# A change to a kernel

A Trainium2 kernel in raw Bass. Each change is traced through the code before it is run; then its result is given, and at the end why.

## The kernel

This version passes the check below. Parts that the changes do not touch are left out, as marked.

~~~python
import concourse.bass as bass
from concourse import mybir
from contextlib import ExitStack
B, D, H, HD = 4, 256, 16, 16
P = 128
G = D // P
TB = 128
CH = 32
NC = TB // CH
N = B * TB
KC = 4
HIST = KC - 1
E, EG, TOPG, TOPK, SCALING = 32, 4, 2, 8, 2.5
EI = 128
SHARED = 2
NS = 16
QB = 32
TILE = 256
EW = 2 * G * EI + D
F32, I32 = mybir.dt.float32, mybir.dt.int32
ALU, ACT, AX = mybir.AluOpType, mybir.ActivationFunctionType, mybir.AxisListType
STEP_MAGIC = 1.5 * 2.0 ** 20
TAKEN = -3.0e38
LOG_EXP = "natural_log_exp_and_others"
TILE_BANKS = {"T": (0,), "GU": (1, 2, 3), "YT": (4,)}
LAG = 2
class Ring:
    def __init__(self, full, empty):
        self.full, self.empty = full, empty
        self.used, self.place, self.turn = [0] * len(full), {}, {}
    def take(self, name, i, banks):
        turn = self.turn.get(banks, 0)
        bank = banks[turn % len(banks)]
        self.turn[banks] = turn + 1
        self.place[name, i] = bank, self.used[bank]
        self.used[bank] += 1
        return self.place[name, i]
    def filled(self, engine, name, i):
        bank, use = self.place[name, i]
        engine.wait_ge(self.full[bank], use + 1)
        return bank
    def emptied(self, engine, name, i):
        bank, use = self.place[name, i]
        engine.wait_ge(self.empty[bank], use + 1)
class Steps:
    def __init__(self, sem):
        self.sem, self.n = sem, 0
    def did(self, instruction):
        instruction.then_inc(self.sem, 1)
        self.n += 1
    def wait(self, engine, back=0):
        engine.wait_ge(self.sem, self.n - back)
def stages(j, NB):
    on = {s: j + ahead for s, ahead in (("A", 2), ("B", 1), ("C", 0), ("P", -1)) if 0 <= j + ahead < NB}
    if "P" in on and (on["P"] + 1) % (NB // 2) == 0:
        on["H"] = on["P"] // (NB // 2)
    return on
def network_kernel(nc, x, wproj, wo, wdelta, wb_state, wgate, wc_state, wshared, wexp, wquant, sel,
                   ident, heads, mean, drow, brow, gbrow, convw, onorm, alog, bdelta, lower, out):
    T = x.shape[1]
# ... lines 61 to 67 stand in the diff
    NQ = -(-NTH // P)
    ROWS = E * CAP + E * TILE
# ... lines 70 to 75 stand in the diff
            return ctx.enter_context(nc.sbuf_tensor(name, shape, dt))
        def sb1(name, shape, dt=F32):
            return first.enter_context(nc.sbuf_tensor(name, shape, dt))
        def sem(name):
            return ctx.enter_context(nc.semaphore(name))
        identity = sb("identity", [P, P])
        w_quant = sb("w_quant", [P, G, D])
        one_col = sb("one_col", [P, 1])
        zero_col = sb("zero_col", [P, 1])
        eps_col = sb("eps_col", [P, 1])
        eps5_col = sb("eps5_col", [P, 1])
        least_col = sb("least_col", [P, 1])
        less_col = sb("less_col", [P, 1])
# ... lines 89 to 95 stand in the diff
        ones_all = sb("ones_all", [P, P])
        macc = sb("macc", [P, NC + 1, E])
        ecap1 = sb("ecap1", [P, E])
        tile_no = sb("tile_no", [P, NQ])
        tab = sb("tab", [P, HALVES, P], I32)
        ztab = sb("ztab", [P, HALVES, E], I32)
        cnt = sb("cnt", [P, E])
        cnt_i = sb("cnt_i", [P, E], I32)
        ntile = sb("ntile", [P, E])
        t_incl = sb("t_incl", [P, E])
        cmp_t = sb("cmp_t", [P, NQ, E])
        mul_t = sb("mul_t", [P, NQ, E])
        tab_f = sb("tab_f", [P, 2, 4])
        zeros = sb("zeros", [P, 2 * D])
        w_delta = sb("w_delta", [P, G, D])
        w_bs = sb("w_bs", [P, G, 2 * NS])
        w_cs = sb("w_cs", [P, D])
        d_diag = sb("d_diag", [P, G, P])
        bias_row = sb("bias_row", [1, 2 * D])
        ones_mean = sb("ones_mean", [P, 2 * NS])
        b_delta = sb("b_delta", [P, G])
        qs = sb("qs", [P, NC * D // QB, 3])
        w_proj = sb1("w_proj", [P, G, 4, D])
        w_o = sb1("w_o", [P, G, D])
        w_gate = sb1("w_gate", [P, G, E])
        w_shared = sb1("w_shared", [P, SHARED, EW])
        ones_head = sb1("ones_head", [P, P])
        gbias_row = sb1("gbias_row", [P, E])
        conv_w = sb1("conv_w", [P, 3, G, KC])
        o_norm = sb1("o_norm", [P, 1])
        lower_tri = sb1("lower_tri", [P, EG, EG])
        eye = sb1("eye", [P, CH])
        caps = sb1("caps", [P, E])
        m_strict = sb1("m_strict", [P, CH])
        m_incl = sb1("m_incl", [P, CH])
        s_mask = sb1("s_mask", [P, 2 * HD])
        par = sb1("par", [P, 2])
        upto = sb1("upto", [P, P])
        before = sb1("before", [P, P])
        x_in = sb1("x_in", [P, NC, D])
        x_res = sb1("x_res", [P, NC, D])
        sq = sb1("sq", [P, 2 * G, N])
        xn = sq[:, 0:G, :].rearrange("p g (c d) -> p (g c) d", d=D)
        xT = sq[:, G:2 * G, :]
        raw = sb1("raw", [P, 3 * G, B, HIST + TB])
        conv = sb1("conv", [P, 3 * G, N])
        beta = sb1("beta", [P, G, N])
        nq = sb1("nq", [P, 2, 2, G, N])
        kne = sb1("kne", [P, 2, G, N])
        kt = sb1("kt", [P, 2, G, B, NC, 2 * HD])
        bv = sb1("bv", [P, 2, G, B, NC, 2 * HD])
        a_c = sb1("a_c", [P, CH, 2 * H])
        tu = sb1("tu", [P, 2, CH, CH])
        tmp = sb1("tmp", [P, 2 * 240])
        tt = sb1("tt", [P, 2, CH, 2 * H])
        pt = sb1("pt", [P, 2, NC, H, CH])
        r_sb = sb1("r_sb", [P, D])
        u_sb = sb1("u_sb", [P, D])
        s_sb = sb1("s_sb", [P, G, B, 2 * HD])
        o = sb1("o", [P, 2, G, NC, B, 2 * HD])
        sq_o = sb1("sq_o", [P, NC * D])
        oT = sb1("oT", [P, G, N])
        o_rs = sb1("o_rs", [P, NC * H])
        xn_r = sb1("xn_r", [P, NR, NC, D])
        xT1 = sb1("xT1", [P, G, N])
        h_s = sb1("h_s", [P, SHARED, N])
        stats, mv, std, off = ({ph: sb1(f"{name}_{ph}", [P, NC] + tail) for ph in ("pre", "route")}
                               for name, tail in (("stats", [6]), ("mv", [2]), ("std", []), ("off", [])))
        scores = sb1("scores", [P, NC, E])
        choice = sb1("choice", [P, NC, E])
        top_g = sb1("top_g", [P, NC, EG, 8])
        gsum = sb1("gsum", [P, NC, EG])
        cmp1 = sb1("cmp1", [P, NC, EG, EG])
        cmp2 = sb1("cmp2", [P, NC, EG, EG])
        gmask = sb1("gmask", [P, NC, EG])
        top8 = sb1("top8", [P, NC, 8])
        left = sb1("left", [P, NC, E])
        wsum = sb1("wsum", [P, NC])
        gw = sb1("gw", [P, NC, E])
        took = sb1("took", [P, NC, E])
        posv = sb1("posv", [P, NC, E])
        qa0, qb0, qc0 = kne[:, 0, 0, :], kne[:, 0, 1, :], kne[:, 1, 0, :]
        silu_s = sq_o[:, 0:N]
        oh1 = sq_o[:].rearrange("p (c k e) -> p c k e", c=NC, k=TOPK)
        first.close()
        NX, NW, NY, NX3, NH = 6, 6, 4, 4, 3
        SL = -(-(NTH + LAG - 30) // (HB - 2))
        xt = sb("xt", [P, NX, 2, D])
        wr = sb("wr", [P, NW, EW])
        xT2 = sb("xT2", [P, NH, G, TILE])
        sg2 = sb("sg2", [P, NH, TILE])
        h2 = sb("h2", [P, NH, TILE])
# ... lines 188 to 193 stand in the diff
        xa = sb("xa", [P, NC, D])
        xq = sb("xq", [P, NC, D])
        xT3 = sb("xT3", [P, G, N])
        sq3 = sb("sq3", [P, 2 * G, N])
        d_all = sb("d_all", [P, TB])
        d_a = sb("d_a", [P, TB])
        d_bx = sb("d_bx", [P, TB])
        hs = sb("hs", [P, TB])
        h_last = sb("h_last", [P, 1])
        qb = sb("qb", [P, NC * D])
        qc = sb("qc", [P, NC * D])
        quantT = sb("quantT", [P, G, N])
        for ph in ("tail", "quant"):
            for room, name, tail in ((stats, "stats", [6]), (mv, "mv", [2]), (std, "std", []), (off, "off", [])):
                room[ph] = sb(f"{name}_{ph}", [P, NC] + tail)
        ps = ctx.enter_context(nc.psum_tensor("ps", [P, 8, 512], F32))
        ST, AP, RU, QP = 3, 4, 6, 7
        s_const = sem("s_const")
        s_x = sem("s_x")
        s_xres = sem("s_xres")
        s_x1st = sem("s_x1st")
        s_xf = [sem(f"s_xf{n}") for n in range(8)]
        s_xe = [sem(f"s_xe{n}") for n in range(8)]
        ring = Ring(s_xf, s_xe)
        PHASES = ("pre", "route", "tail", "quant")
        s_var, s_ln, s_std, s_off, s_xn = ({ph: sem(f"{name}_{ph}") for ph in PHASES}
                                           for name in ("s_var", "s_ln", "s_std", "s_off", "s_xn"))
        s_init = sem("s_init")
        s_aneg = sem("s_aneg")
        s_ready = sem("s_ready")
        s_wqp = sem("s_wqp")
        s_wq = sem("s_wq")
        s_hist = sem("s_hist")
        s_conv = sem("s_conv")
        s_silu = sem("s_silu")
        s_sq = sem("s_sq")
        s_n2s = sem("s_n2s")
        s_nln = sem("s_nln")
        s_norm = sem("s_norm")
        s_kn = sem("s_kn")
        s_prod = sem("s_prod")
        s_kne = sem("s_kne")
        s_ap = sem("s_ap")
        s_apf = sem("s_apf")
        s_tt = sem("s_tt")
        s_r = sem("s_r")
        s_qs = sem("s_qs")
        s_kt = sem("s_kt")
        s_bv = sem("s_bv")
        s_oT = sem("s_oT")
        s_rev = sem("s_rev")
        s_tr = sem("s_tr")
        s_uev = sem("s_uev")
        s_ku = sem("s_ku")
        s_pu = sem("s_pu")
        s_sev = sem("s_sev")
        s_oev = sem("s_oev")
        s_osq = sem("s_osq")
        s_ored = sem("s_ored")
        s_oln = sem("s_oln")
        s_orn = sem("s_orn")
        s_on = sem("s_on")
        s_took = sem("s_took")
# ... lines 257 to 263 stand in the diff
        s_ztab = sem("s_ztab")
        s_zero = sem("s_zero")
        s_ends = [sem(f"s_ends{h}") for h in range(HALVES)]
        s_xt = [sem(f"s_xt{n}") for n in range(NX)]
        s_wr = [sem(f"s_wr{n}") for n in range(NW)]
        s_2s = sem("s_2s")
        s_ys = [sem(f"s_ys{n}") for n in range(NY)]
        s_x3 = [sem(f"s_x3{n}") for n in range(NX3)]
        s_yg = [sem(f"s_yg{n}") for n in range(2)]
        s_comb = sem("s_comb")
        s_spi = sem("s_spi")
        s_sp = sem("s_sp")
        s_da = sem("s_da")
        s_hs = sem("s_hs")
        s_store = sem("s_store")
        s_d3, s_dq = sem("s_d3"), sem("s_dq")
        constants = ((qa0.rearrange("p (o d) -> p o d", d=D), wquant), (identity[:], ident), (a_log[:], alog),
                     (o_norm[:], onorm), (w_proj[:], wproj), (conv_w[:], convw), (ones_head[:], heads),
                     (w_o[:], wo), (w_gate[:], wgate), (gbias_row[:], gbrow), (lower_tri[:], lower),
                     (w_shared[:], wshared), (w_delta[:], wdelta), (w_bs[:], wb_state),
                     (d_diag[:].rearrange("p k d -> p (k d)"), drow), (bias_row[:, 0:D], brow[0:1, :]),
                     (bias_row[:, D:2 * D], brow[0:1, :]),
                     (ones_mean[:], mean), (b_delta[:], bdelta))
        constants += tuple((w_cs[32 * b:32 * b + 32, :], wc_state[32 * b:32 * b + 32, b * D:(b + 1) * D])
# ... lines 288 to 294 stand in the diff
        def by_quadrant(dram, sbuf):
            for b in range(B):
                yield dram[b].rearrange("(c t) d -> t c d", t=CH), sbuf[quad(b)]
        @block.tensor
        def _(pe):
            pe.wait_ge(s_const, ALL_CONST)
            pe.wait_ge(s_ready, 1)
            for g in range(G):
                for n in range(G):
                    last = pe.transpose(ps[:, g, n * P:(n + 1) * P],
                                        qa0[:, n * D + g * P:n * D + (g + 1) * P], identity[:])
                last.then_inc(s_wqp, 1)
            pe.wait_ge(s_wq, 2)
            pe.matmul(ps[:, ST, 0:D], identity[:], zeros[:, 0:D], start=True, stop=True)
            def into(name, i):
                bank, use = ring.take(name, i, TILE_BANKS.get(name, banks))
                if use:
                    pe.wait_ge(s_xe[bank], use)
                return bank
            def done(last, bank):
                last.then_inc(s_xf[bank], 1)
            banks = (0, 1, 2)
            def turn_rows(name, i, src, *gs):
                for g in gs or range(G):
                    bank = into(f"{name}{g}", i)
                    for c in range(NC):
                        last = pe.transpose(ps[:, bank, c * P:(c + 1) * P], src[:, c, g * P:(g + 1) * P],
                                            identity[:])
                    done(last, bank)
            def pairs(i, c):
                pe.wait_ge(s_kne, 2 * (i + 1))
                pe.wait_ge(s_prod, i + 1)
                pe.wait_ge(s_apf, NC * i + c)
                for b in range(B):
                    for e in range(2):
                        for g in range(G):
                            at = slice(b * TB + c * CH, b * TB + (c + 1) * CH)
                            for q in range(4):
                                last = pe.matmul(ps[quad(q), AP + g, b * 128 + e * 64:b * 128 + e * 64 + 64],
                                                 kne[quad(q), e, g, at], nq[quad(q), i % 2, :, g, at],
                                                 start=True, stop=True)
                last.then_inc(s_ap, 1)
            def from_state(j, c):
                n = NC * j + c
                pe.wait_ge(s_prod, j + 1)
                pe.wait_ge(s_sev, n + 1)
                if n:
                    pe.wait_ge(s_uev, n)
                    pe.wait_ge(s_oev, n)
                for kind, bank in ((0, RU), (1, QP)):
                    for g in range(G):
                        for b in range(B):
                            for q in range(4):
                                last = pe.matmul(ps[quad(q), bank, 32 * (4 * g + b):32 * (4 * g + b) + 32],
                                                 nq[quad(q), j % 2, kind, g, b * TB + c * CH:b * TB + (c + 1) * CH],
                                                 s_sb[quad(q), g, b, :], start=kind == 0 or (g == 0 and b == 0),
                                                 stop=kind == 0, skip_group_check=kind == 1)
                    if kind == 0:
# ... lines 353 to 386 left out
            def input_turn(i, g):
                pe.wait_ge(s_xn["pre"], i + 1)
# ... lines 389 to 413 left out
            def route_turn(p, g):
                pe.wait_ge(s_xn["route"], p + 1)
                turn_rows("RT", p, xn_r[:, p % NR], g)
# ... lines 417 to 457 left out
            for j in range(-2, NB + 1):
                on = stages(j, NB)
                a, b_, p = on.get("A"), on.get("B"), on.get("P")
                A, Bs, C, Ps = a is not None, b_ is not None, "C" in on, p is not None
# ... lines 462 to 469 left out
                if Ps:
# ... lines 471 to 481 left out
                if Ps:
# ... lines 483 to 494 left out
                if Ps:
# ... lines 496 to 500 left out
                if Ps:
# ... lines 502 to 504 left out
                if Ps:
# ... lines 506 to 511 left out
                if Ps:
# ... lines 513 to 515 left out
                if Ps:
# ... lines 517 to 536 left out
                if Ps:
# ... lines 538 to 541 left out
                if Ps:
# ... lines 543 to 588 left out
            pe.wait_ge(s_tab, HALVES)
# ... lines 590 to 592 left out
            def delta_turns(i):
                pe.wait_ge(s_xn["tail"], i + 1)
# ... lines 595 to 622 left out
            def quant_turns(i):
                pe.wait_ge(s_xn["quant"], i + 1)
# ... lines 625 to 665 left out
            for i in range(NB):
                if i == HB - 2:
# ... lines 668 to 683 left out
                    slots(2)
                    deltas(i + 1)
                    slots(1)
                    inputs(i + 1)
                    slots(2)
                    means(i + 1)
                slots(SL - 15)
            quant_turns(NB - 1)
            quant_rows(NB - 1, 0, 1)
        @block.sync
        def _(sp):
            for dst, src in constants:
                sp.dma_start(dst, src).then_inc(s_const, 16)
            def load_x(i):
                if i:
                    sp.wait_ge(s_xn["pre"], i)
                for src, dst in by_quadrant(x[:, i * TB:(i + 1) * TB, :], x_in):
                    sp.dma_start(dst, src).then_inc(s_x, 16)
            def load_res(i):
                if i:
                    sp.wait_ge(s_x1, i)
                    sp.dma_start(x1s[i - 1], x_res[:].rearrange("p c d -> p (c d)")).then_inc(s_x1st, 16)
                    sp.wait_ge(s_x1st, 16 * i)
                if i < NB:
                    for src, dst in by_quadrant(x[:, i * TB:(i + 1) * TB, :], x_res):
                        sp.dma_start(dst, src).then_inc(s_xres, 16)
            load_x(0)
            load_x(1)
            load_res(0)
            sp.wait_ge(s_init, 1)
            for h in range(HALVES):
                for n in range(E):
                    sp.dma_start(xs[h][E * CAP + n * TILE:E * CAP + (n + 1) * TILE, :]
                                 .rearrange("(p r) d -> p (r d)", r=2), zeros[:]).then_inc(s_zero, 16)
            def clear_end(h, e):
                sp.wait_ge(s_ztab, h + 1)
                at = sp.value_load(ztab[0:1, h, e:e + 1], min_val=0, max_val=ROWS - TILE)
                sp.dma_start(xs[h][bass.ds(at, TILE), :].rearrange("(p r) d -> p (r d)", r=2), zeros[:])\
                    .then_inc(s_ends[h], 16)
            load_x(2)
            load_x(3)
            for j in range(1, NB + 1):
                if j + 3 < NB:
                    load_x(j + 3)
                load_res(j)
                if j == HB + 1:
                    for e in range(E):
                        clear_end(0, e)
# ... lines 732 to 738 stand in the diff
                if t >= NX:
                    ring.filled(sp, "T", t - NX)
                sp.dma_start(xt[:, t % NX].rearrange("p r d -> p (r d)"),
                             xs[h][bass.ds(at, TILE), :].rearrange("(p r) d -> p (r d)", r=2))\
                    .then_inc(s_xt[t % NX], 16)
                q = 4 + n // P
                e = sp.value_load(tab[q:q + 1, h, n % P:n % P + 1], min_val=0, max_val=E - 1)
                if t >= NW:
                    ring.filled(sp, "YT", t - NW)
                sp.dma_start(wr[:, t % NW, :], wexp[bass.ds(e, 1), :, :].rearrange("o p w -> p (o w)"))\
                    .then_inc(s_wr[t % NW], 16)
# ... lines 750 to 772 stand in the diff
                h = i // HB
                if i % HB == 0:
                    for n in range(NY):
                        pool.wait_ge(s_ys[n], 16 * (-(-(NTH * (h + 1) - n) // NY)))
                for c in range(NC):
                    n = NC * i + c
                    if n >= NG:
                        pool.wait_ge(s_comb, n - NG + 1)
                    for k in range(TOPK):
                        if fetched >= 2:
                            pool.wait_ge(s_yg[fetched % 2], 16 * (fetched // 2))
                        nc.gpsimd.indirect_dma_start(
                            yg[:, n % NG, k, :], None,
                            ys[h][:, :], bass.IndirectOffsetOnAxis(idx_y[:, i, c, k:k + 1], 0))\
                            .then_inc(s_yg[fetched % 2], 16)
                        fetched += 1
        @block.scalar
        def _(act):
            CONV_ORDER = (2, 3, 0, 1, 4, 5)
            def root(ph, i):
                nc.scalar.preload_act_table_set(LOG_EXP)
                act.wait_ge(s_var[ph], NC * (i + 1))
                nc.scalar.activation(std[ph][:], mv[ph][:, :, 1], ACT.Ln, bias=eps5_col[:]).then_inc(s_ln[ph], 1)
                act.wait_ge(s_ln[ph], i + 1)
                nc.scalar.activation(std[ph][:], std[ph][:], ACT.Exp, scale=-0.5).then_inc(s_std[ph], 1)
            def rows(ph, i, dst, src):
                act.wait_ge(s_off[ph], i + 1)
                for c in range(NC):
                    last = nc.scalar.activation(dst[:, c, :], src[:, c, :], ACT.Identity, bias=off[ph][:, c:c + 1],
                                                scale=std[ph][:, c:c + 1])
                last.then_inc(s_xn[ph], 1)
            def input_rows(i):
# ... lines 805 to 813 stand in the diff
                rows("tail", i, xa, x3[:, i % NX3])
            def empty(name, i, dst, func=ACT.Copy, **more):
                bank = ring.filled(act, name, i)
                src = ps[:, bank, :]
                if len(dst.shape) == 3:
                    src = src.rearrange("p (c d) -> p c d", c=dst.shape[1])
                nc.scalar.activation(dst, src, func, **more).then_inc(s_xe[bank], 1)
            act.wait_ge(s_const, ALL_CONST)
            nc.scalar.activation(a_neg[:], a_log[:], ACT.Exp).then_inc(s_aneg, 1)
            for g in range(G):
                act.wait_ge(s_wqp, g + 1)
                nc.scalar.activation(w_quant[:, g, :], ps[:, g, 0:D], ACT.Copy).then_inc(s_wq, 1)
            def key_halves(i):
                act.wait_ge(s_kn, i + 1)
                if i:
                    act.wait_ge(s_ap, NC * i)
                for e in range(2):
                    nc.scalar.activation(kne[:, e], conv[:, G:2 * G, :], ACT.Copy, scale=par[:, e:e + 1])\
                        .then_inc(s_kne, 1)
            def new_rows(j, c):
                n = NC * j + c
                act.wait_ge(s_pu, n + 1)
                if j >= 2:
                    act.wait_ge(s_oT, j - 1)
                nc.scalar.activation(o[:, j % 2, :, c].rearrange("p g b m -> p g (b m)"),
                                     ps[:, QP, 0:D].rearrange("p (g n) -> p g n", g=G), ACT.Copy).then_inc(s_oev, 1)
            def new_values(j, c):
                n = NC * j + c
                act.wait_ge(s_tr, n + 1)
                if n:
                    act.wait_ge(s_pu, n)
                    act.wait_ge(s_ku, n)
                nc.scalar.activation(u_sb[:], ps[:, RU, D:2 * D], ACT.Copy).then_inc(s_uev, 1)
            def history(i):
                nc.scalar.activation(raw[:, :, :, 0:HIST], raw[:, :, :, TB:TB + HIST], ACT.Copy).then_inc(s_hist, 1)
                act.wait_ge(s_hist, i + 1)
            def raws(i, *ns):
                for n in ns:
                    bank = ring.filled(act, f"PROJ{n}", i)
                    if i:
                        act.wait_ge(s_bv, i)
                    by_chunk = ps[:, bank, :].rearrange("p (c b t) -> p b c t", c=NC, b=B)
                    nc.scalar.activation(conv[:, n, :].rearrange("p (b c t) -> p b c t", b=B, c=NC), by_chunk,
                                         ACT.Copy, scale=conv_w[:, n // G, n % G, HIST:])
                    nc.scalar.activation(raw[:, n, :, HIST:].rearrange("p b (c t) -> p b c t", c=NC), by_chunk,
                                         ACT.Copy).then_inc(s_xe[bank], 1)
            def betas(i, *gs):
                act.wait_ge(s_prod, i)
                for g in gs:
# ... lines 863 to 884 left out
                                         bias=least_col[:]).then_inc(s_nln, 1)
                for n in range(2):
                    act.wait_ge(s_nln, 2 * i + n + 1)
                    nc.scalar.activation(sq[:, G * n:G * n + G, :], sq[:, G * n:G * n + G, :], ACT.Exp,
                                         scale=-0.5).then_inc(s_norm, 1)
            def squares(p):
                act.wait_ge(s_oev, NC * (p + 1))
                if p:
                    act.wait_ge(s_idx, p)
                nc.scalar.activation(sq_o[:], o[:, p % 2].rearrange("p g c b m -> p (g c b m)"), ACT.Square).then_inc(s_osq, 1)
            def inverses(p):
                nc.scalar.preload_act_table_set(LOG_EXP)
                act.wait_ge(s_ored, p + 1)
                nc.scalar.activation(o_rs[:], o_rs[:], ACT.Ln, bias=eps_col[:], scale=1.0 / HD).then_inc(s_oln, 1)
                act.wait_ge(s_oln, p + 1)
                nc.scalar.activation(o_rs[:], o_rs[:], ACT.Exp, scale=-0.5).then_inc(s_orn, 1)
            def halves(name, i, dst, *gs):
                for g in gs or range(G):
                    empty(f"{name}{g}", i, dst[:, g, :])
            def sigmoids(p):
                bank = ring.filled(act, "LG", p)
                nc.scalar.activation(scores[:], ps[:, bank, 0:NC * E].rearrange("p (c e) -> p c e", c=NC),
                                     ACT.Sigmoid).then_inc(s_xe[bank], 1)
            def gate(p, n):
                if n:
                    ring.emptied(act, f"SU{n - 1}", p)
                empty(f"SG{n}", p, silu_s, ACT.Silu)
            act.wait_ge(s_ready, 1)
            for j in range(-2, NB + 1):
                on = stages(j, NB)
                a, b_, p = on.get("A"), on.get("B"), on.get("P")
                A, Bs, C, Ps = a is not None, b_ is not None, "C" in on, p is not None
                if Bs:
                    key_halves(b_)
                if Ps:
                    squares(p)
                    inverses(p)
                if A:
                    root("pre", a)
                if C:
                    new_values(j, 0)
                if A:
                    input_rows(a)
                if Ps:
                    root("route", p)
                if A:
                    halves("XT", a, xT, 1)
                    halves("XT", a, xT, 0)
                if Ps:
# ... lines 934 to 939 stand in the diff
                    history(a)
                    raws(a, 3)
                    raws(a, 2)
                    raws(a, 0)
                if Ps:
                    halves("RT", p, xT1, 0)
                if A:
                    raws(a, 5)
                    raws(a, 1)
                if C:
                    new_values(j, 1)
                if Ps:
                    gate(p, 0)
                if A:
                    betas(a, 1)
                if C:
                    new_rows(j, 1)
                if A:
                    silus(a, 0)
                    raws(a, 4)
                if Ps:
                    gate(p, 1)
                    sigmoids(p)
                if A:
                    silus(a, 1)
                if C:
                    new_values(j, 2)
                if A:
                    betas(a, 0)
                if C:
                    new_rows(j, 2)
                if A:
                    silus(a, 2)
                    silus(a, 3)
                    raised(a, 0)
                    raised(a, 1)
                    silus(a, 4)
                    raised(a, 3)
                if C:
                    new_values(j, 3)
                if A:
                    raised(a, 2)
                    norms(a)
                    silus(a, 5)
                if C:
                    new_rows(j, 3)
            def tile_in(t):
                if t >= NH:
# ... lines 988 to 1077 left out
            for i in range(NB):
                if i == HB - 2:
# ... lines 1080 to 1104 left out
        def _(dve):
# ... lines 1106 to 1125 left out
            def quantize(qa, qb, qc, n, st, between=None):
# ... lines 1127 to 1130 left out
                st.did(V.tensor_scalar(qb.bitcast(I32), qa.bitcast(I32), 0x7FFFFFFF, None, ALU.bitwise_and))
# ... lines 1132 to 1144 left out
                st.did(V.tensor_scalar(qc.bitcast(I32), qb.bitcast(I32), 0x7F800000, None, ALU.bitwise_and))
# ... lines 1146 to 1276 left out
            def solve(j0, j1):
                for j in range(j0, j1):
                    rows = CH - 1 - j
                    part = tmp[:, 0:2 * rows * j].rearrange("p (s i k) -> p s i k", s=2, k=j)
                    sT.wait(dve)
                    sT.did(V.tensor_tensor(part, tu[:, :, j + 1:, j:j + 1].broadcast_to([P, 2, rows, j]),
                                           tu[:, :, j:j + 1, 0:j].broadcast_to([P, 2, rows, j]), ALU.mult))
# ... lines 1284 to 1310 left out
            def head_norm(p):
                dve.wait_ge(s_orn, p + 1)
                flat = o[:, p % 2].rearrange("p g c b m -> p (g c b m)")
                rows = flat.rearrange("p (n d) -> p n d", d=HD)
                V.tensor_tensor(rows, rows, o_rs[:].unsqueeze(2).broadcast_to([P, NC * H, HD]), ALU.mult)\
# ... lines 1316 to 1320 left out
            def residual(p):
# ... lines 1322 to 1328 left out
                norm_stats(x_res, "route", sP)
            def route_rows(p):
                offsets("route", p)
# ... lines 1332 to 1349 left out
                st.did(V.tensor_tensor(cmp2[:], cmp2[:], lower_tri[:].unsqueeze(1).broadcast_to([P, NC, EG, EG]),
                                       ALU.mult))
                st.wait(dve)
                st.did(V.tensor_tensor(cmp1[:], cmp1[:], cmp2[:], ALU.add))
                st.wait(dve)
                st.did(V.tensor_reduce(gmask[:], cmp1[:], AX.X, ALU.add))
                st.wait(dve)
                st.did(V.tensor_scalar(gmask[:], gmask[:], float(TOPG), None, ALU.is_lt))
                st.wait(dve)
                grouped = choice[:].rearrange("p c (g s) -> p (c g) s", s=S)
                st.did(V.tensor_tensor(grouped, grouped, gmask[:].rearrange("p c g -> p (c g)").unsqueeze(2)
                                       .broadcast_to([P, NC * EG, S]), ALU.mult))
                st.wait(dve)
                st.did(V.tensor_scalar(choice[:], choice[:], 0.0, None, ALU.add))
                st.wait(dve)
                for c in range(NC):
                    st.did(V.max(top8[:, c, :], choice[:, c, :]))
                for c in range(NC):
                    st.wait(dve, NC - 1)
                    st.did(V.match_replace(left[:, c, :], top8[:, c, :], choice[:, c, :], TAKEN))
                st.wait(dve)
                st.did(V.tensor_scalar(took[:], left[:], TAKEN, None, ALU.is_equal))
                if p:
                    st.did(V.tensor_copy(macc[:, 0, :], macc[:, NC, :]))
                st.wait(dve)
                for c in range(NC):
                    last = V.tensor_tensor(macc[:, c + 1, :], macc[:, c, :], took[:, c, :], ALU.add)
                    if c < NC - 1:
                        st.did(last)
                        st.wait(dve)
                last.then_inc(s_took, 1)
                st.did(V.tensor_tensor(gw[:], took[:], scores[:], ALU.mult))
                st.wait(dve)
                st.did(V.tensor_reduce(wsum[:], gw[:], AX.X, ALU.add))
                st.wait(dve)
                st.did(V.tensor_scalar(wsum[:], wsum[:], 1e-20, None, ALU.add))
                st.wait(dve)
                st.did(V.reciprocal(wsum[:], wsum[:]))
                st.wait(dve)
                st.did(V.scalar_tensor_tensor(gw[:], gw[:], SCALING, wsum[:].unsqueeze(2).broadcast_to([P, NC, E]),
                                              ALU.mult, ALU.mult))
            def positions(p):
                st = sP
                bank = ring.filled(dve, "RK", p)
                V.tensor_tensor(posv[:], ps[:, bank, 0:NC * E].rearrange("p (c e) -> p c e", c=NC),
                                ecap1[:].unsqueeze(1).broadcast_to([P, NC, E]), ALU.add).then_inc(s_xe[bank], 1)
                ring.emptied(dve, "RK", p)
                st.did(V.tensor_tensor(posv[:], posv[:], took[:], ALU.mult))
                st.wait(dve)
# ... lines 1399 to 1405 stand in the diff
                st.did(V.tensor_tensor(oh1, oh1, gw[:].unsqueeze(2).broadcast_to([P, NC, TOPK, E]), ALU.mult))
                st.wait(dve)
                V.tensor_reduce(wsel[:, p], oh1, AX.X, ALU.add).then_inc(s_idx, 1)
            def gated(p, n):
                ring.emptied(dve, f"SG{n}", p)
                bank = ring.filled(dve, f"SU{n}", p)
                V.tensor_tensor(h_s[:, n, :], silu_s, ps[:, bank, :], ALU.mult).then_inc(s_xe[bank], 1)
            def shared_rows(p):
                dve.wait_ge(s_xn["route"], p + 1)
                row = x_res[:].rearrange("p (m two) d -> p m (two d)", two=2)
                for m in range(2):
                    bank = ring.filled(dve, f"SD{m}", p)
                    V.tensor_tensor(row[:, m], row[:, m], ps[:, bank, :], ALU.add).then_inc(s_xe[bank], 1)
                ring.emptied(dve, "SD0", p)
                ring.emptied(dve, "SD1", p)
                dve.sem_inc(s_x1, 1)
            def tables(h):
                st = sP
                bank = ring.filled(dve, "CN", h)
                V.tensor_copy(cnt[:], ps[:, bank, 0:E]).then_inc(s_xe[bank], 1)
                st.did(V.memset(macc[:, NC, :], 0.0))
                ring.emptied(dve, "CN", h)
                V.scalar_tensor_tensor(ztab[:, h], cnt[:], -1.0, ecap1[:], ALU.add, ALU.add).then_inc(s_ztab, 1)
                st.did(V.tensor_scalar(cnt_i[:], cnt[:], float(TILE - 1), None, ALU.add))
                st.wait(dve)
                st.did(V.tensor_scalar(cnt_i[:], cnt_i[:], 8, None, ALU.logical_shift_right))
                st.wait(dve)
                st.did(V.tensor_copy(ntile[:], cnt_i[:]))
                st.did(V.memset(steps_y[:, h, 0:1], 0.0))
                st.wait(dve, 1)
                st.did(V.tensor_scalar(steps_y[:, h, 1:], ntile[:, 0:E - 1], float(TILE), -float(CAP),
                                       ALU.mult, ALU.add))
                st.did(V.tensor_tensor_scan(t_incl[:], ones_all[:, 0:E], ntile[:], zero_col[:], ALU.mult, ALU.add))
                st.wait(dve)
                upto = t_incl[:].unsqueeze(1).broadcast_to([P, NQ, E])
                st.did(V.tensor_tensor(cmp_t[:], upto, tile_no[:].unsqueeze(2).broadcast_to([P, NQ, E]), ALU.is_le))
                st.wait(dve)
                st.did(V.tensor_reduce(tab_f[:, 1, 0:NQ], cmp_t[:], AX.X, ALU.add))
                st.did(V.tensor_tensor(mul_t[:], cmp_t[:], upto, ALU.mult))
                st.wait(dve)
                st.did(V.tensor_reduce(tab_f[:, 0, 0:NQ], mul_t[:], AX.X, ALU.max))
                st.wait(dve)
                st.did(V.tensor_tensor(tab_f[:, 0, 0:NQ], tile_no[:], tab_f[:, 0, 0:NQ], ALU.subtract))
                st.wait(dve)
                st.did(V.tensor_scalar(tab_f[:, 0, 0:NQ], tab_f[:, 0, 0:NQ], float(TILE), None, ALU.mult))
                st.wait(dve)
                st.did(V.scalar_tensor_tensor(tab_f[:, 0, 0:NQ], tab_f[:, 1, 0:NQ], float(CAP), tab_f[:, 0, 0:NQ],
                                              ALU.mult, ALU.add))
                st.wait(dve)
# ... lines 1455 to 1458 left out
                dve.sem_inc(s_tab, 1)
            for j in range(-2, NB + 1):
                on = stages(j, NB)
                a, b_, p = on.get("A"), on.get("B"), on.get("P")
                A, Bs, C, Ps = a is not None, b_ is not None, "C" in on, p is not None
                if C:
                    right_side(j, 0)
                if Ps:
# ... lines 1467 to 1469 left out
                if Ps:
# ... lines 1471 to 1477 left out
                if Ps:
# ... lines 1479 to 1483 left out
                if Ps:
# ... lines 1485 to 1502 left out
                if Ps:
# ... lines 1504 to 1512 left out
                if Ps:
# ... lines 1514 to 1518 left out
                if Ps:
# ... lines 1520 to 1525 left out
                if Ps:
# ... lines 1527 to 1533 left out
                if Ps:
# ... lines 1535 to 1540 left out
            def rows_of_y(p):
                h = p // HB
                st = s3
                shape = [P, NC, TOPK, E]
                st.did(V.tensor_tensor(oh2[:], pos8[:, p].unsqueeze(3).broadcast_to(shape),
# ... lines 1546 to 1552 left out
                V.scalar_tensor_tensor(idx_y[:, p], sum2[:], -1.0, pos8[:, p], ALU.add, ALU.add)\
# ... lines 1554 to 1573 left out
            def combine(i, c, k0=0, k1=TOPK):
                n = NC * i + c
                for way in range(2):
                    dve.wait_ge(s_yg[way], 16 * TOPK // 2 * (n + 1))
# ... lines 1578 to 1580 left out
                for k in range(k0, k1):
# ... lines 1582 to 1585 left out
                    if k < TOPK - 1:
                        s3.did(last)
                if k1 == TOPK:
                    last.then_inc(s_comb, 1)
            def combine_between(i, c):
                combine(i, c, 0, TOPK // 2)
                slots(1)
                combine(i, c, TOPK // 2)
# ... lines 1594 to 1619 left out
            def quant_rows(i):
# ... lines 1621 to 1625 left out
                quantize(xq[:].rearrange("p c d -> p (c d)"), qb[:], qc[:], NC * D // QB, sQ, slots)\
                    .then_inc(s_xn["quant"], 1)
# ... lines 1628 to 1638 left out
            for i in range(NB):
                if i == HB - 2:
# ... lines 1641 to 1662 left out
                if i < HB - 2:
                    slots(SL - 21)
            add("QO", NB - 1)
def kernel(**inputs):
# ... lines 1667 to 1682 left out
    def rows(v):
        return np.ascontiguousarray(np.broadcast_to(v, (P,) + v.shape))
    arrays = {
# ... lines 1686 to 1704 left out
        "drow": rows(a["L1_attn_D"]),
        "brow": rows(a["L1_ffn_bias"]),
        "gbrow": rows(a["L0_ffn_gate_bias"]),
# ... lines 1708 to 1712 left out
        "lower": rows(np.tril(np.ones((EG, EG), np.float32), -1)),
    }
    nc = bacc.Bacc("TRN2", target_bir_lowering=False, num_devices=1)
    aps = {n: nc.dram_tensor(f"in_{n}", v.shape, mybir.dt.from_np(v.dtype), kind="ExternalInput").ap()
           for n, v in arrays.items()}
    out = nc.dram_tensor("out", a["L0_attn_x"].shape, F32, kind="ExternalOutput").ap()
# ... lines 1719 to 1721 left out
~~~

## The check

Each version is built for the chip and then run in the instruction-level simulator with its race detector on. The run must end, and the outputs must be finite and agree with the reference within bounds. A version can fail by a data race, a semaphore race, a deadlock, NaN or inf, wrong values, a read of memory that it has not written, or a refusal by the build. The simulator fills memory that was never written with NaN and refuses most reads of bytes that still belong to an earlier tile.

## Change 1, to the kernel above

~~~diff
--- before.py
+++ after.py
@@ -61,7 +61,7 @@
     NB = T // TB
     HALVES = 2
     HB = NB // HALVES
-    NR = 3
+    NR = 2
     CAP = B * T // HALVES + TILE
     NTH = B * T // HALVES * TOPK // TILE + E - 1
     NT = HALVES * NTH
@@ -70,6 +70,7 @@
     xs = [nc.dram_tensor(f"scr_xs{h}", [ROWS, D], F32, kind="Internal").ap() for h in range(HALVES)]
     ys = [nc.dram_tensor(f"scr_ys{h}", [NTH * TILE, D], F32, kind="Internal").ap() for h in range(HALVES)]
     x1s = nc.dram_tensor("scr_x1", [NB, P, NC * D], F32, kind="Internal").ap()
+    xns = nc.dram_tensor("scr_xn", [NB - HB, P, NC * D], F32, kind="Internal").ap()
     with ExitStack() as ctx:
         first = ctx.enter_context(ExitStack())
         def sb(name, shape, dt=F32):
@@ -89,7 +90,7 @@
         a_neg = sb("a_neg", [P, 1])
         a_log = sb("a_log", [P, 1])
         wsel = sb("wsel", [P, NB, NC, TOPK])
-        idx = sb("idx", [P, NR, NC, TOPK], I32)
+        idx = sb("idx", [P, NB, NC, TOPK], I32)
         idx_y = sb("idx_y", [P, NB, NC, TOPK], I32)
         pos8 = sb("pos8", [P, NB, NC, TOPK])
         steps_y = sb("steps_y", [P, HALVES, E])
@@ -188,6 +189,7 @@
         y2 = sb("y2", [P, NY, 2, D])
         oh2 = sb("oh2", [P, NC, TOPK, E])
         sum2 = sb("sum2", [P, NC, TOPK])
+        late = sb("late", [P, 2, NC, D])
         NG = 6
         yg = sb("yg", [P, NG, TOPK, D])
         x3 = sb("x3", [P, NX3, NC, D])
@@ -257,7 +259,9 @@
         s_idx = sem("s_idx")
         s_idx_y = sem("s_idx_y")
         s_x1 = sem("s_x1")
-        s_scat = sem("s_scat")
+        s_scat = [sem(f"s_scat{n}") for n in range(2)]
+        s_xr = [sem(f"s_xr{n}") for n in range(2)]
+        s_late = sem("s_late")
         s_dA, s_dB, s_dP, s_dT = (sem(f"s_d{n}") for n in "ABPT")
         s_tabf = sem("s_tabf")
         s_tab = sem("s_tab")
@@ -288,7 +292,7 @@
                            for b in range(B))
         ALL_CONST = 16 * len(constants)
         CHUNKS = NC * NB
-        SENT = 16 * NC * TOPK
+        SENT = 16 * NC * TOPK // 2
         block = ctx.enter_context(nc.Block())
         def quad(b):
             return slice(32 * b, 32 * b + 32)
@@ -732,7 +736,8 @@
             sp.wait_ge(s_tab, HALVES)
             sp.wait_ge(s_zero, 16 * HALVES * E)
             sp.wait_ge(s_ends[0], 16 * E)
-            sp.wait_ge(s_scat, SENT * HB)
+            for way in range(2):
+                sp.wait_ge(s_scat[way], SENT * HB)
             def load_tile(t):
                 h, n = t // NTH, t % NTH
                 at = sp.value_load(tab[n // P:n // P + 1, h, n % P:n % P + 1], min_val=0, max_val=ROWS - TILE)
@@ -750,23 +755,41 @@
             for t in range(NT):
                 if t == NTH:
                     sp.wait_ge(s_ends[1], 16 * E)
-                    sp.wait_ge(s_scat, SENT * NB)
+                    for way in range(2):
+                        sp.wait_ge(s_scat[way], SENT * NB)
                 load_tile(t)
                 if t % 4 == 3 and t < 4 * E:
                     clear_end(1, t // 4)
             sp.wait_ge(s_store, 64 * NB)
         @block.gpsimd
         def _(pool):
-            for i in range(NB):
-                pool.wait_ge(s_idx, i + 1)
+            def scatter(i, rows, under_way):
                 for c in range(NC):
                     for k in range(TOPK):
-                        sent = (NC * i + c) * TOPK + k
-                        if sent:
-                            pool.wait_ge(s_scat, 16 * sent)
+                        n = (NC * i + c) * TOPK + k
+                        landed = n - under_way
+                        if landed >= 0:
+                            pool.wait_ge(s_scat[landed % 2], 16 * (landed // 2 + 1))
                         nc.gpsimd.indirect_dma_start(
-                            xs[i // HB][:, :], bass.IndirectOffsetOnAxis(idx[:, i % NR, c, k:k + 1], 0),
-                            xn_r[:, i % NR, c, :], None).then_inc(s_scat, 16)
+                            xs[i // HB][:, :], bass.IndirectOffsetOnAxis(idx[:, i, c, k:k + 1], 0),
+                            rows[:, c, :], None).then_inc(s_scat[n % 2], 16)
+            def load_rows(i):
+                nc.gpsimd.dma_start(late[:, i % 2].rearrange("p c d -> p (c d)"), xns[i - HB]).then_inc(s_late, 16)
+            for i in range(HB):
+                pool.wait_ge(s_idx, i + 1)
+                scatter(i, xn_r[:, i % NR], 1)
+            pool.wait_ge(s_idx, NB)
+            pool.wait_ge(s_tab, HALVES)
+            for way in range(2):
+                pool.wait_ge(s_xr[way], 16 * (NB - HB) // 2)
+            load_rows(HB)
+            for i in range(HB, NB):
+                for way in range(2):
+                    pool.wait_ge(s_scat[way], SENT * i)
+                if i + 1 < NB:
+                    load_rows(i + 1)
+                pool.wait_ge(s_late, 16 * (i - HB + 1))
+                scatter(i, late[:, i % 2], 2)
             pool.wait_ge(s_idx_y, NB)
             fetched = 0
             for i in range(NB):
@@ -805,9 +828,15 @@
                 act.wait_ge(s_prod, i)
                 rows("pre", i, xn, x_in)
             def route_rows(p):
-                if p >= NR:
-                    act.wait_ge(s_scat, SENT * (p - NR + 1))
+                if NR <= p < HB + NR:
+                    for way in range(2):
+                        act.wait_ge(s_scat[way], SENT * (p - NR + 1))
+                elif p >= NR:
+                    act.wait_ge(s_xr[p % 2], 16 * ((p - NR - HB) // 2 + 1))
                 rows("route", p, xn_r[:, p % NR], x_res)
+            def keep_rows(p):
+                act.wait_ge(s_xn["route"], p + 1)
+                act.dma_start(xns[p - HB], xn_r[:, p % NR].rearrange("p c d -> p (c d)")).then_inc(s_xr[p % 2], 16)
             def tail_rows(i):
                 if i:
                     ring.filled(act, "XT31", i - 1)
@@ -934,6 +963,8 @@
                     route_rows(p)
                 if C:
                     new_rows(j, 0)
+                if Ps and p >= HB:
+                    keep_rows(p)
                 if Ps:
                     halves("RT", p, xT1, 1)
                 if A:
@@ -1399,7 +1430,7 @@
                 for c in range(NC):
                     st.did(V.max(pos8[:, p, c, :], posv[:, c, :]))
                 st.wait(dve)
-                st.did(V.tensor_scalar(idx[:, p % NR], pos8[:, p], -1.0, None, ALU.add))
+                st.did(V.tensor_scalar(idx[:, p], pos8[:, p], -1.0, None, ALU.add))
                 st.did(V.tensor_tensor(oh1, posv[:].unsqueeze(2).broadcast_to([P, NC, TOPK, E]),
                                        pos8[:, p].unsqueeze(3).broadcast_to([P, NC, TOPK, E]), ALU.is_equal))
                 st.wait(dve)
~~~

### Trace

1. The diff, hunk by hunk.
- `NR` goes from 3 to 2: `xn_r` has two slots.
- New DRAM scratch `xns`, shape `[NB - HB, P, NC * D]`.
- `idx` gets one slot per block (`NB` instead of `NR`).
- New SBUF tensor `late`, `[P, 2, NC, D]`, allocated after `first.close()`.
- `s_scat` becomes two semaphores; `s_xr[0..1]` and `s_late` are new.
- `SENT` halves: 16·4·8/2 = 256 per semaphore per block.
- SP waits on both `s_scat` ways before tile 0 and before tile `NTH`.
- Pool: `scatter` alternates `s_scat[n % 2]`. The first half scatters from `xn_r`. The second half is loaded from `xns` into `late` by `load_rows` and scattered from there.
- ACT `route_rows` gets split waits; `keep_rows` stores `xn_r` to `xns` on `s_xr[p % 2]`.
- `keep_rows(p)` is called for `p >= HB`.
- DVE writes `idx[:, p]`.

`T` is not printed. The counts below take NB = 16, HB = 8 as an example; the argument needs only NB − HB ≥ 2.

2. `s_scat` in the first half, `under_way = 1`. Scatter n waits on `s_scat[(n-1) % 2] >= 16 * ((n-1) // 2 + 1)`.
- n = 1: way 0 ≥ 16, scatter 0.
- n = 2: way 1 ≥ 16, scatter 1.
- n = 3: way 0 ≥ 32, scatters 0 and 2.
- n = 255: way 0 ≥ 16·128, all even scatters up to 254.

One DMA is in flight at a time, so each value has one meaning. A block is 32 scatters, 16 per way, 256 counts, which agrees with `SENT`.

3. `s_scat` in the second half, `under_way = 2`. Scatter n waits on `s_scat[n % 2] >= 16 * ((n-2) // 2 + 1)`. For n = 256 that is way 0 ≥ 2048, already met by `SENT * i` = 2048. For n = 258 it is way 0 ≥ 2064, scatter 256 complete. Two DMAs are in flight, but on different semaphores: a DMA on a way is issued only after the previous one on that way has its full 16. The waits `SENT * i`, `SENT * HB` and `SENT * NB` are therefore exact on both ways.

4. Can `rows("route", p, ...)` overwrite a slot of `xn_r` still being read? With two slots, p follows p − 2.
- p = 2: waits both ways ≥ 256, block 0 scattered.
- p = 9: `p < HB + NR` holds, waits ≥ 256·8, block 7 scattered.
- p = 10: `s_xr[0] >= 16 * ((10-2-8)//2 + 1)` = 16, `keep_rows(8)`.
- p = 11: `s_xr[1] >= 16`, `keep_rows(9)`.
- p = 15: `s_xr[1] >= 48`, stores 9, 11, 13.

Each `s_xr` way has one store in flight, since `keep_rows(p)` follows `route_rows(p)`, which waited for store p − 2. The PE reader `route_turn(p - 2)` is covered by ACT's own `halves("RT", ...)`, whose `ring.filled` waits come earlier in ACT's stream. The DMA readers and the PE reader are all closed.

5. `keep_rows` reads `xn_r[:, p % NR]` after `act.wait_ge(s_xn["route"], p + 1)`, which the last activation of `rows` increments on completion. It is a plain fp32 copy from SBUF to DRAM issued by ACT, with no cast. `xns[p - HB]` has one writer. Pool reads it only after `s_xr[way] >= 16 * (NB - HB) // 2` = 64 on both ways, which is all eight stores.

6. Does `late` overwrite live bytes of the first phase? It may alias tensors freed by `first.close()`. The first write, `load_rows(HB)`, follows `pool.wait_ge(s_idx, NB)`, `pool.wait_ge(s_tab, HALVES)` and the `s_xr` waits. SP's first write into `xt`, another tensor of the second phase, also stands behind `s_tab >= HALVES`, and behind its own `load_res(NB)` with `s_x1st >= 16 * NB`. Pool has no wait on `s_x1st`, so if `late` lay over `x_res`, the final store of `x_res` would be unordered with it. By declaration order `late` starts after xt 12 KiB, wr 18, xT2 6, sg2 3, h2 3, y2 8, oh2 4 and sum2 0.125 KiB, about 54 KiB into the freed area. `x_res` starts after roughly 8 + 2 + 0.25 + 6 + 0.5 + 2 + 4, about 23 KiB, and ends near 27 KiB. On that layout they do not meet. The allocator's placement and the end of the first phase are left out.

7. Slot reuse in `late`. On trip i, `load_rows(i + 1)` writes slot (i+1) % 2, last read by `scatter(i - 1)`. The waits `s_scat[way] >= SENT * i` precede it and cover every scatter of blocks below i. The write-after-read is closed by that line.

8. `s_late`. Is the wait met only by the load it is meant for? The lines in order:
- `load_rows(HB)`: load of block 8 into slot 0, `then_inc(s_late, 16)`.
- Trip i = 8: `s_scat` waits, already met by the first half.
- `load_rows(9)`: load into slot 1, `then_inc(s_late, 16)`, with no wait on `s_late` before it.
- `pool.wait_ge(s_late, 16 * (i - HB + 1))` = 16.
- `scatter(8, late[:, 0], 2)`.

Two DMAs are in flight on one semaphore when the wait for 16 is made. The Trainium skill, page "DMA: Bandwidth & Descriptors", states that each of the 16 engines posts its own +1 as its share lands, and that with two DMAs on one semaphore the later one's early completions can fill the count before the earlier has fully landed. A value of 16 can be 10 from load 8 plus 6 from load 9. Nothing between the two issues waits for load 8, and sharing the Pool queue does not order completions. The wait can be met by different increments, and `scatter(8)` can then read stale partitions of `late[:, 0]`.

9. Later trips, too, issue the next load before their wait. Trip 9: the `s_scat` waits cover block 8's scatters. `load_rows(10)` is issued, then the wait is for 32 out of a possible 48. The last trip, i = 15, issues no load and waits for 128, the full total, which is exact.

10. Deadlock? ACT's waits for p ≤ 9 need only first-half scatters, which need `s_idx` of earlier blocks. Pool's second half needs `s_idx`, `s_tab` and `s_xr`, none of which depend on it in the printed lines. SP waits for `SENT * NB` at `t == NTH`; Pool's scatters need nothing from SP's tile loop. The gathers come after all scatters and wait on `s_ys`. No cycle appears.

11. `idx[:, p]` has one writer per slot, published by `s_idx` after `st.wait(dve)`; second-half reads follow `s_idx >= NB`. `clear_end(1, e)` zeroes rows from `cnt - 1 + ecap1`, which by `posv = rank + ecap1` and `idx = pos8 - 1` appears to lie past the last scattered row, though it now overlaps in time with indirect scatters into `xs[1]`; the setup of `ecap1` is left out. Space: `xn_r` shrinks 4 KiB, `idx` grows under 2 KiB, `late` adds 8 KiB; the total cannot be formed.

12. Weighing. The `s_late` wait for 16 on trip i = HB is ambiguous on every schedule, because the code issues the second load before it. It is met right after the first phase, before `scatter(HB)` reads `late`, so it precedes any data race or wrong value that follows from it. The aliasing of `late`, the `clear_end` overlap and the space total are only possible faults resting on unprinted lines. The forecast is a semaphore race on `s_late`.

Verdict before the run: it fails with a semaphore race (chance of passing: 7 in 100).

### Result

The version failed with a semaphore race.

~~~text
SemaphoreRace: Pool (I-40363) waits for semaphore $183 s_late >= 16, which can be met by Pool (I-40358) (incremented it to 16) and also by Pool (I-40361) (incremented it to 32): on hardware the wait may pass after either.
~~~

## Trying a fix

Step 8 found this fault. The first increment, to 16, is `load_rows(HB)` (I-40358); the second, to 32, is `load_rows(i + 1)` (I-40361), issued before the wait (I-40363). A repair must wait before that second issue; swapping the lines needs no further semaphore.

~~~diff
--- before.py
+++ after.py
@@ -787,7 +787,7 @@
                 for way in range(2):
                     pool.wait_ge(s_scat[way], SENT * i)
+                pool.wait_ge(s_late, 16 * (i - HB + 1))
                 if i + 1 < NB:
                     load_rows(i + 1)
-                pool.wait_ge(s_late, 16 * (i - HB + 1))
                 scatter(i, late[:, i % 2], 2)
             pool.wait_ge(s_idx_y, NB)
~~~

At each wait exactly i - HB + 1 loads have been issued, so 16 * (i - HB + 1) is the full total, and the next load is ordered after the wait. The `s_scat` waits still guard the slot, and the load still precedes `scatter(i, ...)`. No count, space or cycle is added. The remaining risk is a fault hidden behind this one: `late` over first-phase bytes, or `clear_end(1, e)` beside the scatters. A pass is likely. Chance of passing: 86 in 100.

The patched version passed the check.

The run confirms the cure in the simulator; the patched version was not run on a chip. At each wait on `s_late` only the load that is waited for can still be in flight, so the total is exact. The patch gives up the overlap of two loads, while `load_rows(i + 1)` may still run beside `scatter(i, late[:, i % 2], 2)`. A repair need not wait before the second issue, as the try says: one semaphore for each slot of `late` would also make each wait exact. The printed lines show no second place with this slip.

## Why change 1 failed

The deciding rule is from the Trainium skill, page "DMA: Bandwidth & Descriptors": when two DMAs are in flight on one semaphore, the later one's early completions can fill the count before the earlier has fully landed, so a wait below their full count does not show that the earlier one's data has landed. Before the change there was no such load: the scatters read `xn_r`, which ACT had filled, behind `s_idx`. A chip could be harmed: `scatter(i, late[:, i % 2], 2)` could send stale partitions of `late` into `xs[1]` (not run).

The trace in hindsight. Step 8 decided it.

The patched version leaves the placement of `late`, `clear_end(1, e)` and the tensor sizes unchanged, so the doubts of steps 6 and 11 raised nothing in the simulator and the build found space. NB = 16 was an assumed example.

Step 6 rested on unprinted allocator placement and compared `late` with `x_res` alone; by its own reckoning `late` would lie over `conv` and `beta`, whose last uses it did not trace. Step 4's PE-reader argument rested on left-out lines around the calls of `route_turn`, and step 11 on the unprinted setup of `ecap1`.

To carry over. When more than one DMA may be in flight on a semaphore, as when a change prefetches into a second slot before waiting for the current one, count the DMAs in flight on it at the wait: a wait below their total can be met by a mix of them. Issue the next DMA after the wait, wait for the full total, or give each slot its own semaphore.
